# A change to a kernel

A Trainium2 kernel in raw Bass. Each change is traced through the code before it is run; then its result is given, and at the end why.

## The inputs

From the reference program:

~~~python
kernel_name = 'mk_seq_preln_d1_jaxref_r4_a006e2'
~~~

The reference program's inputs, by name, type and shape:

~~~text
L0_attn_x: float32 [2, 2048, 256]
L0_attn_wq: float32 [256, 256]
L0_attn_bq: float32 [256]
L0_attn_wk: float32 [256, 256]
L0_attn_bk: float32 [256]
L0_attn_wv: float32 [256, 256]
L0_attn_bv: float32 [256]
L0_attn_wo: float32 [256, 256]
L0_attn_bo: float32 [256]
L0_attn_w3d: float32 [3, 256]
L0_attn_b3d: float32 [3]
L0_ffn_gate_w: float32 [8, 256]
L0_ffn_gate_bias: float32 [8]
L0_ffn_w1: float32 [8, 256, 256]
L0_ffn_w3: float32 [8, 256, 256]
L0_ffn_w2: float32 [8, 256, 256]
L0_ffn_sw1: float32 [512, 256]
L0_ffn_sw3: float32 [512, 256]
L0_ffn_sw2: float32 [256, 512]
~~~

## The kernel

This version passes the check below. Parts that the changes do not touch are left out, as marked.

~~~python
import concourse.bass as bass
from concourse import mybir
from contextlib import ExitStack
P = 128
NB, S, D = 2, 2048, 256
NT = NB * S // P
TB = S // P
GT = 4
GB = TB // GT
KC = D // P
MW = D + 4
# ... lines 12 to 19 stand in the diff
NS = 512
MC = NS // P
NSLOT = NT * TOPK + NX - 1
N_CHOSEN = 21
RW = D + 6
# ... lines 25 to 32 left out
i32 = mybir.dt.int32
# ... lines 34 to 36 left out
AX = mybir.AxisListType
# ... lines 38 to 41 left out
def attention_and_experts(nc, x, wv, bv, woT, bo, w3dT, b3d, gateT, gate_bias, wT, sw13T, sw2T, out):
    x_v = x.rearrange("b (t p) d -> p (b t) d", p=P)
    out_v = out.rearrange("b (t p) d -> p (b t) d", p=P)
    xs = nc.dram_tensor("slots_in", (NSLOT * P, RW), f32, kind="Internal").ap()
    ys = nc.dram_tensor("token_out", ((TOPK * NT + NSLOT) * P, D), f32, kind="Internal").ap()
# ... lines 47 to 49 left out
    X = outer.enter_context(nc.sbuf_tensor("X", [P, NT, RW], f32))
    st1 = outer.enter_context(nc.sbuf_tensor("st1", [P, NT, 6], f32))
    with ExitStack() as ctx:
        def sb(name, shape, dt=f32):
            return ctx.enter_context(nc.sbuf_tensor(name, shape, dt))
        def sem(name):
            return ctx.enter_context(nc.semaphore(name))
        w3_raw = sb("w3_raw", [P, KC, MW - D])
        mean_of = sb("mean_of", [P, P])
        wst = sb("wst", [P, KC, 6])
        wmv = sb("wmv", [P, KC, 2])
        M_hi = sb("M_hi", [P, KC, MW], f32r)
        M_lo = sb("M_lo", [P, KC, MW], f32r)
        bv_col = sb("bv_col", [P, KC])
        bv_all = sb("bv_all", [P, KC, P])
# ... lines 65 to 71 stand in the diff
        no_row = sb("no_row", [P, NSLOT])
        one_zero = sb("one_zero", [P, TB, 2])
        st = sb("st", [P, TB, 6])
        mv = sb("mv", [P, TB, 2])
        std = sb("std", [P, TB])
        rstd = sb("rstd", [P, TB])
# ... lines 78 to 94 stand in the diff
        QT = sb("QT", [P, S], f32r)
        KTh = sb("KTh", [P, S], f32r)
        KTl = sb("KTl", [P, S], f32r)
        E = sb("E", [P, TRI])
        rden = sb("rden", [P, GT])
        with ExitStack() as first:
            def early(name, shape):
# ... lines 102 to 115 stand in the diff
        s_zero = sem("s_zero")
        s_wv = sem("s_wv")
        s_wo = sem("s_wo")
        s_w3 = sem("s_w3")
        s_bcol = sem("s_bcol")
        s_b3 = sem("s_b3")
        s_bo = sem("s_bo")
# ... lines 123 to 125 left out
        s_w3m = sem("s_w3m")
        s_w3c = sem("s_w3c")
        s_Mps = sem("s_Mps")
        s_const = sem("s_const")
        s_cps = sem("s_cps")
        s_bv = sem("s_bv")
        s_shift = sem("s_shift")
# ... lines 133 to 135 left out
        s_st = sem("s_st")
# ... lines 137 to 139 left out
        s_T = sem("s_T")
        s_xth = sem("s_xth")
        s_xtl = sem("s_xtl")
        s_vps = [sem(f"s_vps{i}") for i in range(2)]
        s_voh = sem("s_voh")
        s_pos = sem("s_pos")
# ... lines 146 to 154 stand in the diff
        s_dist = sem("s_dist")
        s_exp = sem("s_exp")
        s_eh = sem("s_eh")
        s_eh_act = sem("s_eh_act")
# ... lines 159 to 164 left out
        def off(kt):
            return sum(S - P * k for k in range(kt))
        def block_of(Q, kt):
            q0 = max(P * kt, GT * P * Q)
            w = GT * P * (Q + 1) - q0
            at = off(kt) + q0 - P * kt
            return E[:, at:at + w], q0, w
        blocks = [(Q, kt) for Q in range(GB) for kt in range(GT * Q + GT)]
        NBLK = len(blocks)
        halves = [range(0, GB // 2), range(GB // 2, GB)]
        sq_blocks = [(Q, kt) for half in halves for kt in range(GT * half[-1] + GT)
                     for Q in range(max(kt // GT, half[0]), half[-1] + 1)]
        N_HI_POOL = blocks.index((halves[1][0], 0))
# ... lines 178 to 183 stand in the diff
        @block.sync
        def _(sp):
            for b in range(NB):
                for g in range(GB):
                    n = b * GB + g
                    if b > 0:
                        sp.wait_ge(s_x[g], 16 * b)
                    sp.dma_start(X[:, n * GT:(n + 1) * GT, 0:D], x_v[:, n * GT:(n + 1) * GT, :]).then_inc(s_x[g], 16)
            sp.wait_ge(s_const, 11)
            for i in range(0, NSLOT, 9):
                w = min(9, NSLOT - i)
                sp.dma_start(xs_p[:, i:i + w, :], blank[:, :].unsqueeze(1).to_broadcast([P, w, RW]))\
                  .then_inc(s_zero, 16)
            sp.wait_ge(s_zero, 128)
            sp.dma_start(xs_p[:, :, HOME:HOME + 1], no_row[:, :].unsqueeze(2), allow_slow_non_contiguous=True)\
              .then_inc(s_zero, 16)
            sp.wait_ge(s_zero, 144)
# ... lines 201 to 207 stand in the diff
            pool.memset(one_zero[:, :, 0], 1.0).then_inc(s_const, 1)
            pool.memset(one_zero[:, :, 1], 0.0).then_inc(s_const, 1)
            pool.memset(blank[:, :], 0.0).then_inc(s_const, 1)
            pool.iota(no_row[:, :], pattern=[[P, NSLOT]], base=TOPK * NT * P, channel_multiplier=1,
                      allow_small_or_imprecise_dtypes=True).then_inc(s_const, 1)
            pool.wait_ge(s_const, 9)
            pool.memset(blank[:, FIRST:FIRST + 1], -1.0).then_inc(s_const, 1)
            pool.affine_select(out=ident[:, :], in_=ident[:, :], compare_op=ALU.not_equal, fill=1.0, base=0,
                               pattern=[[-1, P]], channel_multiplier=1).then_inc(s_const, 1)
# ... lines 217 to 224 stand in the diff
                            .then_inc(s_xc, 1)
                def diagonal(kt):
                    blk = E[:, off(kt):off(kt) + P]
                    pool.wait_ge(s_e2, b * NBLK + sq_blocks.index((kt // GT, kt)) + 1 + NQ)
                    pool.affine_select(out=blk, in_=blk, compare_op=ALU.is_ge, fill=1.0e30, base=0,
                                       pattern=[[1, P]], channel_multiplier=-1).then_inc(s_diag, 1)
                    pool.wait_ge(s_diag, 2 * (b * TB + kt) + 1)
                    pool.affine_select(out=blk, in_=blk, compare_op=ALU.not_equal, fill=0.0, base=0,
                                       pattern=[[1, P]], channel_multiplier=-1).then_inc(s_diag, 1)
                def high_part(n):
                    blk, _, w = block_of(*blocks[n])
                    pool.wait_ge(s_exp, b * NBLK + n + 1)
# ... lines 237 to 248 stand in the diff
                    diagonal(kt)
                for n in range(NE, N_HI_POOL):
                    high_part(n)
        @block.scalar
        def _(act):
            act.dma_start(wv_raw[:, :, :], wv.rearrange("(c p) n -> p c n", c=KC)).then_inc(s_wv, 16)
            act.dma_start(woT_raw[:, :, :], woT.rearrange("(c p) n -> p c n", c=KC)).then_inc(s_wo, 16)
            act.dma_start(w3_raw[:, :, 0:3], w3dT.rearrange("(c p) n -> p c n", c=KC)).then_inc(s_w3, 16)
            act.dma_start(bv_col[:, :], bv.rearrange("(c p) -> p c", c=KC), allow_slow_non_contiguous=True)\
               .then_inc(s_bcol, 16)
            act.dma_start(b3_all[:, :], b3d.rearrange("(a n) -> a n", a=1).to_broadcast([P, 3])).then_inc(s_b3, 16)
            act.dma_start(bo_all[:, :], bo.rearrange("(a n) -> a n", a=1).to_broadcast([P, D])).then_inc(s_bo, 16)
            act.wait_ge(s_const, 11)
            for b in range(NB):
                def deviation(g0, n):
                    tiles = slice(g0 * GT, (g0 + n) * GT)
                    act.wait_ge(s_mv, TB * b + (g0 + n) * GT)
                    act.activation(std[:, tiles], mv[:, tiles, 1], ACT.Sqrt, bias=eps_col[:, 0:1]).then_inc(s_std, n)
                def group_hi(g):
# ... lines 268 to 279 stand in the diff
                    if g + 1 < GB:
                        group_hi(g + 1)
                        if b == 0:
                            deviation(g + 1, 1)
                    act.wait_ge(s_rstd, b * GB + g + 1)
                    for j in range(GT):
                        t = g * GT + j
# ... lines 287 to 303 stand in the diff
                    act.wait_ge(s_eb, b * NBLK + n + 1)
                    act.activation(E_hi[:, n % NE, 0:w], blk, ACT.Copy).then_inc(s_eh_act, 1)
                rows = n = 0
# ... lines 307 to 312 stand in the diff
                    rows += GT * half[-1] + GT
                    act.wait_ge(s_dist, b * NROW + rows)
                    for Q in half:
                        for kt in range(GT * Q + GT):
                            blk = block_of(Q, kt)[0]
                            act.activation(blk, blk, ACT.Exp, scale=-SCALE).then_inc(s_exp, 1)
# ... lines 319 to 324 left out
        def _(dve):
            dve.sem_inc(s_xtl, 2 * KC)
            dve.sem_inc(s_vol, GT)
            dve.sem_inc(s_e2, NQ)
            dve.sem_inc(s_x1, 2 * GT)
            def statistics(b, t):
                if t < TB:
                    if t % GT == 0:
                        dve.wait_ge(s_x[t // GT], 16 * b + 16)
                    dve.bn_stats(st[:, t, :], tile_of(X, b * TB + t)).then_inc(s_st, 1)
                if t >= 1:
                    dve.wait_ge(s_st, b * TB + t)
                    dve.bn_aggr(mv[:, t - 1, :], st[:, t - 1, :]).then_inc(s_mv, 1)
            def first_statistics(g):
                for t in range(g * GT, g * GT + GT):
                    if t == g * GT:
                        dve.wait_ge(s_x[g], 16)
                    dve.bn_stats(st[:, t, :], tile_of(X, t)).then_inc(s_st, 1)
                for t in range(g * GT, g * GT + GT):
                    dve.wait_ge(s_st, t + 1)
                    dve.bn_aggr(mv[:, t, :], st[:, t, :]).then_inc(s_mv, 1)
            def over_std(b, g0, n):
                tiles = slice(g0 * GT, (g0 + n) * GT)
                dve.wait_ge(s_std, b * GB + g0 + n)
                dve.reciprocal(rstd[:, tiles], std[:, tiles]).then_inc(s_rstd, n)
            def group_lo(b, g):
                for c in range(KC):
                    dve.wait_ge(s_xth, KC * (b * GB + g) + c + 1)
                    dve.tensor_tensor(XT_lo[:, g % 2, c, :], T_ps[g % 2][c][:, :],
                                      XT_hi[:, g % 2, c, :].bitcast(f32), ALU.subtract).then_inc(s_xtl, 1)
            dve.wait_ge(s_const, 11)
# ... lines 356 to 362 left out
            for c in range(KC):
                dve.wait_ge(s_wmv, c + 1)
                dve.tensor_scalar(wv_raw[:, c, :], wv_raw[:, c, :], wmv[:, c, 0:1], None, ALU.subtract)\
                   .then_inc(s_wc, 1)
            first_statistics(0)
# ... lines 368 to 376 stand in the diff
            first_statistics(1)
            for c in range(KC):
                dve.wait_ge(s_chi, c + 1)
# ... lines 380 to 385 stand in the diff
                        first_statistics(g + 1)
                    if g + 1 < GB:
                        group_lo(b, g + 1)
                        if b == 0:
                            over_std(0, g + 1, 1)
                    if b == 0 and g == 0:
                        dve.wait_ge(s_b3, 16)
                    dve.wait_ge(s_rstd, b * GB + g + 1)
                    for j in range(GT):
                        t = g * GT + j
                        dve.wait_ge(s_voh, b * TB + t + 1)
                        dve.scalar_tensor_tensor(out=pos[:, t, :], in0=V_ps[j][:, D:D + 3], scalar=rstd[:, t:t + 1],
                                                 in1=b3_all[:, :], op0=ALU.mult, op1=ALU.add).then_inc(s_pos, 1)
# ... lines 399 to 465 stand in the diff
                    dve.tensor_scalar(blk, Q_ps[n % NQ][:, 0:w], 0.0, None, ALU.max).then_inc(s_e2, 1)
                def finish(Q, j):
                    t = b * TB + GT * Q + j
                    n = GT * Q + j
                    if j < GT - 1:
                        dve.wait_ge(s_acc, b * (GT - 1) * GB + (GT - 1) * Q + j + 1)
                    else:
                        dve.wait_ge(s_eb, b * NBLK + blocks.index((Q, GT * Q + j)) + 1 + NE)
                    dve.reciprocal(rden[:, j:j + 1], O_ps[Q % 2][j][:, D:D + 1]).then_inc(s_rd, 1)
                    dve.wait_ge(s_rd, b * TB + n + 1)
                    dve.wait_ge(s_xc, t + 1)
                    dve.scalar_tensor_tensor(out=tile_of(X, t), in0=O_ps[Q % 2][j][:, 0:D], scalar=rden[:, j:j + 1],
                                             in1=tile_of(X, t), op0=ALU.mult, op1=ALU.add).then_inc(s_x1, 1)
                    dve.wait_ge(s_x1, t + 1 + 2 * GT)
                    dve.bn_stats(st1[:, t, :], tile_of(X, t))
                def split_lo(n):
                    blk, _, w = block_of(*blocks[n])
# ... lines 483 to 486 left out
                    dve.tensor_tensor(E_lo[:, n % NE, 0:w], blk, E_hi[:, n % NE, 0:w].bitcast(f32),
                                      ALU.subtract).then_inc(s_el, 1)
                for n, (Q, kt) in enumerate(blocks):
                    split_lo(n)
                    if b + 1 < NB and 0 <= n - N_STAT <= TB:
                        statistics(b + 1, n - N_STAT)
                    if Q > 0 and kt < GT - 1:
                        finish(Q - 1, kt)
                        if kt == GT - 2:
                            finish(Q - 1, kt + 1)
                for j in range(GT):
                    finish(GB - 1, j)
                    if b + 1 < NB and j == 1:
                        group_lo(b + 1, 0)
                if b + 1 < NB:
                    over_std(b + 1, 0, GB)
        @block.tensor
        def _(pe):
            pe.sem_inc(s_eb, NE)
            pe.wait_ge(s_const, 11)
            def group_transpose(b, g):
                G = b * GB + g
                pe.wait_ge(s_x[g], 16 * b + 16)
                for c in range(KC):
                    pe.wait_ge(s_xtl, KC * G + c + 1)
                    for j in range(GT):
                        mm = pe.transpose(T_ps[g % 2][c][:, j * P:(j + 1) * P],
                                          X[:, G * GT + j, c * P:(c + 1) * P], ident[:, :])
                    mm.then_inc(s_T, 1)
            def values(b, g, tiles):
                G = b * GB + g
# ... lines 518 to 523 stand in the diff
                        hi, lo = XT_hi[:, g % 2, c, tok], XT_lo[:, g % 2, c, tok]
                        pe.matmul(out, hi, M_hi[:, c, :], start=(c == 0), stop=False)
                        pe.matmul(out, hi, M_lo[:, c, :], start=False, stop=False)
                        mm = pe.matmul(out, lo, M_hi[:, c, :], start=False, stop=(c == KC - 1))
                    mm.then_inc(s_vps[j % 2], 1)
# ... lines 529 to 531 left out
            for ci in range(KC):
                for cd in range(KC):
                    mm = pe.matmul(M_ps[ci][:, 0:D], wv_raw[:, cd, ci * P:(ci + 1) * P], woT_raw[:, cd, :],
                                   start=(cd == 0), stop=(cd == KC - 1))
# ... lines 536 to 549 stand in the diff
                        values(b, 0, range(2))
                        pe.wait_ge(s_x1, b * TB + 2 * GT)
                        group_transpose(b, 1)
                        values(b, 0, range(2, GT))
                    else:
# ... lines 555 to 591 stand in the diff
                        group_transpose(b + 1, 0)
                    pe.wait_ge(s_el, b * NBLK + n + 1)
                    q0 = max(kt, GT * Q)
                    for qt in range(q0, GT * Q + GT):
                        j = qt - GT * Q
                        if kt == 0:
                            pe.wait_ge(s_x1, b * TB + GT * Q + j + 1)
                        cols = slice((qt - q0) * P, (qt - q0 + 1) * P)
                        pe.matmul(O_ps[Q % 2][j][:, 0:D + 2], E_hi[:, n % NE, cols], VO[:, kt, 0:D + 2],
                                  start=(kt == 0), stop=False)
                        pe.matmul(O_ps[Q % 2][j][:, 0:D], E_hi[:, n % NE, cols], VO[:, kt, D + 2:VW],
                                  start=False, stop=False)
                        mm = pe.matmul(O_ps[Q % 2][j][:, 0:D + 2], E_lo[:, n % NE, cols], VO[:, kt, 0:D + 2],
                                       start=False, stop=(kt == qt))
                        if kt == qt and j < GT - 1:
                            mm.then_inc(s_acc, 1)
                    mm.then_inc(s_eb, 1)
    with ExitStack() as ctx:
        def sb(name, shape, dt=f32):
            return ctx.enter_context(nc.sbuf_tensor(name, shape, dt))
        def sem(name):
            return ctx.enter_context(nc.semaphore(name))
        ident = sb("ident2", [P, P])
# ... lines 615 to 644 left out
        before = sb("before", [P, P], bf16)
        ones_b = sb("ones_b", [P, P], bf16)
        one8 = sb("one8", [P, NX])
        n_i = sb("n_i", [P, NX], i32)
        n_j = sb("n_j", [P, NX], i32)
# ... lines 650 to 654 left out
        expert = sb("expert", [P, NSLOT], i32)
        def whole_and_low(name, shape):
            with nc.sbuf_tensor(name + "_raw", shape, f32) as raw:
# ... lines 658 to 663 left out
        with nc.sbuf_tensor("W_hi", [P, KC, NX, 3 * D], f32r) as W_hi:
            with nc.sbuf_tensor("W_raw", [P, KC, NX, 3 * D], f32) as W_raw:
                pass
            with nc.sbuf_tensor("W_lo", [P, KC, NX, 3 * D], f32r) as W_lo:
# ... lines 668 to 670 left out
        with ExitStack() as first:
            def early(name, shape, dt=f32):
                return first.enter_context(nc.sbuf_tensor(name, shape, dt))
            XN = early("XN2", [P, 2, GT, D])
            sg = early("sg", [P, 2, GT * P])
            lgT = sg
            h_hi = early("h_hi", [P, 2, GT * P], f32r)
            with nc.sbuf_tensor("hf", [P, 2, GT * P], f32) as hf:
                pass
            h_lo = early("h_lo", [P, 2, GT * P], f32r)
            XT_hi = early("XT2_hi", [P, 2, KC, GT * P], f32r)
            XT_lo = early("XT2_lo", [P, 2, KC, GT * P], f32r)
        XS = sb("XS", [P, 4, RW])
        XSN = sb("XSN", [P, 2, D])
# ... lines 685 to 692 left out
        bank = [ctx.enter_context(nc.psum_tensor(f"bank{i}", [P, 512], f32)) for i in range(8)]
        TL_ps, L_ps, LT_ps, C_ps = (bank[0:2], bank[2:4]), bank[4:6], bank[6:8], bank[6:8]
        gs_ps = bank[7][:, 256:256 + NX]
        T_ps, G_ps, U_ps, Z_ps = bank[0:2], bank[2:4], bank[4:6], bank[6:8]
        XT_ps, S_ps, HT_ps, Y_ps = bank[0:2], bank[2:4], bank[4:6], bank[6:8]
        s_const = sem("f_const")
# ... lines 699 to 708 left out
        s_T = sem("f_T")
# ... lines 710 to 766 left out
        def _(sp):
# ... lines 768 to 775 left out
            sp.wait_ge(s_T, N_T + KC * HALF)
# ... lines 777 to 790 left out
            for g in range(NG):
                for t in range(g * GT, g * GT + GT):
                    sp.wait_ge(s_y, t + 1)
                    sp.dma_start(out_v[:, t, :], X[:, t, 0:D]).then_inc(s_out, 16)
            sp.wait_ge(s_out, 16 * NT)
        @block.gpsimd
        def _(pool):
            def const(ins):
                ins.then_inc(s_const, 1)
# ... lines 800 to 813 left out
            pool.wait_ge(s_const, 11)
# ... lines 815 to 824 left out
            def scatter(t, k):
                pool.indirect_dma_start(out=xs,
                                        out_offset=bass.IndirectOffsetOnAxis(ap=slot[k][:, t:t + 1], axis=0),
                                        in_=X[:, t, :], in_offset=None).then_inc(s_sc[t // GT], 16)
# ... lines 829 to 839 left out
            def meta_of(i):
# ... lines 841 to 843 left out
                pool.tensor_tensor(home[:, i:i + 1], back[:, i:i + 1], row[:, HOME:HOME + 1], ALU.add).then_inc(s_meta, 1)
# ... lines 845 to 867 left out
        def _(act):
            act.sem_inc(s_ys, 2)
            act.wait_ge(s_const, 13)
            act.wait_ge(s_gate, 32)
            act.activation(gate_hi[:, :, :], gate_raw[:, :, :], ACT.Copy).then_inc(s_whi, 1)
            def logits_hi(G, v):
                for c in range(KC):
                    act.wait_ge(s_T, G * KC + c + 1)
                    act.activation(XT_hi[:, v, c, :], TL_ps[v][c][:, :], ACT.Copy).then_inc(s_xth, 1)
            def logits_copy(G, v):
                act.wait_ge(s_lps, G + 1)
                act.activation(lgT[0:NX, v, :], L_ps[v][0:NX, :], ACT.Copy).then_inc(s_lc, 1)
# ... lines 880 to 882 left out
            act.activation(std[:, :], mv[:, :, 1], ACT.Sqrt, bias=eps_col[:, 0:1]).then_inc(s_std, 1)
# ... lines 884 to 889 left out
            def group_hi(G):
                for c in range(KC):
                    act.wait_ge(s_T, N_T + KC * G + c + 1)
                    act.activation(XT_hi[:, place(G), c, :], T_ps[c][:, :], ACT.Copy).then_inc(s_xth, 1)
# ... lines 894 to 898 left out
            def chunk_hi(n):
# ... lines 900 to 902 left out
                act.activation(h_hi[:, n % 2, :], hf[:, n % 2, :], ACT.Copy).then_inc(s_hh, 1)
            def shared(groups):
                for G in groups:
                    for n in range(MC * G, MC * G + MC):
# ... lines 907 to 910 left out
                        if n < KC * NX:
                            act.activation(W_hi[:, n % KC, n // KC, :], W_raw[:, n % KC, n // KC, :],
                                           ACT.Copy).then_inc(s_wrh, 1)
# ... lines 914 to 950 left out
        def _(dve):
# ... lines 952 to 956 left out
            dve.wait_ge(s_const, 13)
# ... lines 958 to 962 left out
            def logits_lo(G, v):
                for c in range(KC):
                    dve.wait_ge(s_xth, G * KC + c + 1)
                    dve.tensor_tensor(XT_lo[:, v, c, :], TL_ps[v][c][:, :], XT_hi[:, v, c, :].bitcast(f32),
                                      ALU.subtract).then_inc(s_xtl, 1)
# ... lines 968 to 982 left out
            dve.tensor_copy(X[:, :, MEAN], mv[:, :, 0]).then_inc(s_cols, 1)
# ... lines 984 to 999 left out
            step = [0]
            def done(ins):
                step[0] += 1
                ins.then_inc(s_r, 1)
                dve.wait_ge(s_r, step[0])
# ... lines 1005 to 1152 left out
        def _(pe):
# ... lines 1154 to 1158 left out
            def logits_transpose(G, v):
                for c in range(KC):
                    pe.wait_ge(s_xtl, G * KC + c + 1)
                    for j in range(GT):
                        mm = pe.transpose(TL_ps[v][c][:, j * P:(j + 1) * P], X[:, G * GT + j, c * P:(c + 1) * P],
                                          ident[:, :])
                    mm.then_inc(s_T, 1)
            def logits(G, v):
# ... lines 1167 to 1170 left out
                for c in range(KC):
                    mm = three(L_ps[v][0:NX, :], gate_hi[:, c, :], gate_lo[:, c, :], XT_hi[:, v, c, :],
                               XT_lo[:, v, c, :], c == 0, c == KC - 1)
                mm.then_inc(s_lps, 1)
            def turn_logits(v):
                for j in range(GT):
                    mm = pe.transpose(LT_ps[v][:, j * NX:(j + 1) * NX], lgT[0:NX, v, j * P:(j + 1) * P],
# ... lines 1178 to 1182 left out
            for c in range(KC):
                mm = pe.matmul(gs_ps, ones_f[:, :], gate_raw[:, c, :], start=(c == 0), stop=(c == KC - 1))
# ... lines 1185 to 1196 left out
            def group_transpose(G):
                pe.wait_ge(s_xn, N_XN + GT * G + GT)
                for c in range(KC):
                    pe.wait_ge(s_xtl, N_XTL + KC * (G - 1) + c + 1)
                    for j in range(GT):
                        mm = pe.transpose(T_ps[c][:, j * P:(j + 1) * P], XN[:, place(G), j, c * P:(c + 1) * P],
                                          ident[:, :])
                    mm.then_inc(s_T, 1)
            def products(n):
# ... lines 1206 to 1209 left out
                for w, bk, s_ready in ((0, G_ps, s_g), (NS, U_ps, s_u)):
                    rows = slice(w + m * P, w + (m + 1) * P)
                    for c in range(KC):
                        mm = three(bk[n % 2][:, :], sw13_hi[:, c, rows], sw13_lo[:, c, rows],
                                   XT_hi[:, place(G), c, :], XT_lo[:, place(G), c, :], c == 0, c == KC - 1)
                    mm.then_inc(s_ready, 1)
            def outputs(n):
                G, m = n // MC, n % MC
                pe.wait_ge(s_hl, n + 1)
                for j in range(GT):
# ... lines 1220 to 1222 left out
                    mm = three(Z_ps[j // 2][:, (j % 2) * D:(j % 2 + 1) * D], h_hi[:, n % 2, tok],
# ... lines 1224 to 1256 left out
            def transpose_tokens(i, v, slot4, k4):
                pe.wait_ge(s_sn, i + 1)
                pe.wait_ge(s_xsl, i + 1)
                for c in range(KC):
                    mm = pe.transpose(XT_ps[v][:, c * P:(c + 1) * P], XSN[:, i % 2, c * P:(c + 1) * P], ident[:, :])
                mm.then_inc(s_xsT, 1)
            def gate_up(i, v, q):
# ... lines 1264 to 1266 left out
                for c in range(KC):
                    mm = three(S_ps[v][:, :], XST_hi[:, v, c, :], XST_lo[:, v, c, :], w[c][0], w[c][1],
                               c == 0, c == KC - 1)
                mm.then_inc(s_s1, 1)
            def transpose_hidden(i, v):
                pe.wait_ge(s_hr, i + 3)
                pe.wait_ge(s_hTl, i + 1)
                for c in range(KC):
                    mm = pe.transpose(HT_ps[v][:, c * P:(c + 1) * P], hr[:, v, c * P:(c + 1) * P], ident[:, :])
                mm.then_inc(s_hT, 1)
            def down(i, v, q):
# ... lines 1278 to 1280 left out
                for c in range(KC):
                    mm = three(Y_ps[v][:, 0:D], hT_hi[:, v, c, :], hT_lo[:, v, c, :], w[c][0], w[c][1],
# ... lines 1283 to 1322 left out
~~~

## The check

Each version is built for the chip and then run in the instruction-level simulator with its race detector on. The run must end, and the outputs must be finite and agree with the reference within bounds. A version can fail by a data race, a semaphore race, a deadlock, NaN or inf, wrong values, a read of memory that it has not written, or a refusal by the build. The simulator fills memory that was never written with NaN and refuses most reads of bytes that still belong to an earlier tile.

## Change 1, to the kernel above

~~~diff
--- before.py
+++ after.py
@@ -12,8 +12,11 @@
 VW = 2 * D + 2
 TRI = sum(S - P * k for k in range(TB))
 KR = 32
+NR = 2 * KR
+ONE_Q, ONE_K = 27, 29
 NQ = 4
-N_FQ, N_FKH, N_POS = 30, 34, 45
+N_H, N_LH, N_LL, N_FQ, N_POS = 2, 4, 7, 14, 15
+N_ACT, N_DVE = 10, 2
 NE = 8
 NG = NT // GT
 NX, TOPK = 8, 2
@@ -65,7 +68,10 @@
         bo_all = sb("bo_all", [P, D])
         b3_all = sb("b3_all", [P, 3])
         shift = sb("shift", [P, D])
-        one_f = sb("one_f", [1, P])
+        w3_sq = sb("w3_sq", [P, KC, 3])
+        reach = sb("reach", [P, 3])
+        most = sb("most", [P, 2])
+        part = sb("part", [P, 2])
         ident = sb("ident", [P, P])
         eps_col = sb("eps_col", [P, 1])
         blank = sb("blank", [P, RW])
@@ -78,17 +84,15 @@
         VO = sb("VO", [P, TB, VW], f32r)
         pos = sb("pos", [P, TB, 3])
         pmax = sb("pmax", [P, 1])
-        pmax_row = sb("pmax_row", [1, 1])
         pbits = sb("pbits", [P, 1], i32)
         magic = sb("magic", [P, 1])
         hsum = sb("hsum", [P, TB, 3])
-        h = sb("h", [P, TB, 3])
         l = sb("l", [P, TB, 3])
-        lh = sb("lh", [P, TB, 3], f32r)
+        terms = sb("terms", [P, TB, 9])
         t3 = sb("t3", [P, TB, 3])
         t3b = sb("t3b", [P, TB, 3])
-        nrm = sb("nrm", [P, 2, TB])
-        nrm_hi = sb("nrm_hi", [P, 2, TB], f32r)
+        nrm = sb("nrm", [P, TB, 2])
+        nrm2 = sb("nrm2", [P, TB, 2, 2])
         with ExitStack() as first:
             XT_hi = first.enter_context(nc.sbuf_tensor("XT_hi", [P, 2, KC, GT * P], f32r))
             XT_lo = first.enter_context(nc.sbuf_tensor("XT_lo", [P, 2, KC, GT * P], f32r))
@@ -102,14 +106,15 @@
                 return first.enter_context(nc.sbuf_tensor(name, shape, f32))
             wv_raw = early("wv_raw", [P, KC, D])
             woT_raw = early("woT_raw", [P, KC, D])
-            FQ = early("FQ", [P, TB, P])
-            FKh = early("FKh", [P, TB, P])
-            FKl = early("FKl", [P, TB, P])
+            FQ = early("FQ", [P, TB, 2, KR])
+            FK = early("FK", [P, TB, 2, KR])
         E_hi = sb("E_hi", [P, NE, 512], f32r)
         E_lo = sb("E_lo", [P, NE, 512], f32r)
         bank = [ctx.enter_context(nc.psum_tensor(f"a_bank{i}", [P, 512], f32)) for i in range(8)]
         T_ps, V_ps = (bank[0:2], bank[6:8]), bank[2:6]
-        M_ps, c_ps, w3_ps, turn_ps, spread_ps = bank[2:4], bank[4], bank[5], bank[0], bank[1]
+        M_ps = bank[2:4]
+        c_ps, w3_ps, reach_ps = bank[4][:, 0:D], bank[5][:, 0:3], bank[5][:, 4:7]
+        F_ps = bank[4:8]
         O_ps = (bank[0:4], bank[4:8])
         Q_ps = bank[0:4]
         s_x = [sem(f"s_x_group{g}") for g in range(GB)]
@@ -146,9 +151,16 @@
         s_vol = sem("s_vol")
         s_fz = sem("s_fz")
         s_f = sem("s_f")
-        s_pt = sem("s_pt")
+        s_c = sem("s_c")
+        s_w3q = sem("s_w3q")
+        s_rps = sem("s_rps")
+        s_reach = sem("s_reach")
+        s_part = sem("s_part")
+        s_magic = sem("s_magic")
+        s_fka = sem("s_fka")
         s_ft = sem("s_ft")
         s_fr = sem("s_fr")
+        s_frd = sem("s_frd")
         s_q = sem("s_q")
         s_e2 = sem("s_e2")
         s_diag = sem("s_diag")
@@ -178,6 +190,15 @@
         AHEAD = 3
         N_STAT = NBLK - 6 - TB
         NROW = sum(GT * half[-1] + GT for half in halves)
+        TURNS = [("Q", 0), ("K", 0), ("Q", 1), ("K", 1), ("Q", 2), ("Q", 3), ("K", 2), ("K", 3)]
+        N_FIRST = 3
+        BY_DVE = (0, 2)
+        def copied_by_act(n):
+            return sum(2 if TURNS[m][0] == "K" else 1 for m in range(n) if m not in BY_DVE)
+        def copied_by_dve(n):
+            return sum(m in BY_DVE for m in range(n))
+        def columns(g):
+            return slice(g * GT * P, (g + 1) * GT * P)
         def row_of(half, kt):
             q0, q1 = max(P * kt, GT * P * half[0]), GT * P * (half[-1] + 1)
             return E[:, off(kt) + q0 - P * kt:off(kt) + q1 - P * kt]
@@ -201,7 +222,7 @@
         @block.gpsimd
         def _(pool):
             pool.memset(ident[:, :], 0.0).then_inc(s_const, 1)
-            pool.memset(one_f[:, :], 1.0).then_inc(s_const, 1)
+            pool.memset(part[:, :], 0.0).then_inc(s_const, 1)
             pool.memset(eps_col[:, :], EPS).then_inc(s_const, 1)
             pool.memset(mean_of[:, :], 1.0 / D).then_inc(s_const, 1)
             pool.memset(w3_raw[:, :, 3:MW - D], 0.0).then_inc(s_const, 1)
@@ -217,8 +238,15 @@
             for b in range(NB):
                 if b > 0:
                     pool.wait_ge(s_eb, b * NBLK + NE)
-                for F in (FQ, FKh, FKl):
-                    pool.memset(F[:, :, :], 0.0).then_inc(s_fz, 1)
+                for F, at in ((FQ, ONE_Q), (FK, ONE_K)):
+                    pool.memset(F[:, :, :, :], 0.0).then_inc(s_fz, 1)
+                    pool.wait_ge(s_fz, 4 * b + (2 if F is FQ else 4) - 1)
+                    pool.memset(F[:, :, :, at:at + 2], 1.0).then_inc(s_fz, 1)
+                if b == 0:
+                    pool.wait_ge(s_fz, 4)
+                    pool.memset(part[0:KR, 0:1], 1.0).then_inc(s_part, 1)
+                    pool.memset(part[KR:NR, 1:2], 1.0).then_inc(s_part, 1)
+                    pool.wait_ge(s_part, 2)
                 def add_shift(tiles):
                     for t in tiles:
                         pool.tensor_tensor(tile_of(X, b * TB + t), tile_of(X, b * TB + t), shift[:, :], ALU.add)\
@@ -237,12 +265,17 @@
                     pool.wait_ge(s_eb, b * NBLK + n + 1)
                     pool.tensor_copy(E_hi[:, n % NE, 0:w], blk).then_inc(s_eh, 1)
                 half = GT * len(halves[0])
-                pool.wait_ge(s_f, N_POS * (b + 1))
-                pool.wait_ge(s_shift, 1)
-                add_shift(range(TB - GT))
+                if b == 0:
+                    pool.wait_ge(s_c, 1)
+                    pool.wait_ge(s_bo, 16)
+                    pool.tensor_tensor(shift[:, :], shift[:, :], bo_all[:, :], ALU.add).then_inc(s_shift, 1)
+                    pool.wait_ge(s_shift, 1)
+                pool.wait_ge(s_st, TB * (b + 1))
+                for g in range(GB):
+                    pool.wait_ge(s_T, KC * ((b * GB + g) + 1))
+                    add_shift(range(g * GT, g * GT + GT))
                 for kt in range(half):
                     diagonal(kt)
-                add_shift(range(TB - GT, TB))
                 for n in range(NE):
                     high_part(n)
                 for kt in range(half, TB):
@@ -268,12 +301,21 @@
                     for c in range(KC):
                         act.wait_ge(s_T, KC * (b * GB + g) + c + 1)
                         act.activation(XT_hi[:, g % 2, c, :], T_ps[g % 2][c][:, :], ACT.Copy).then_inc(s_xth, 1)
+                if b == 0:
+                    act.wait_ge(s_bcol, 16)
+                    for c in range(KC):
+                        act.activation(bv_all[:, c, :], bv_col[:, c:c + 1].to_broadcast([P, P]), ACT.Copy)\
+                           .then_inc(s_bv, 1)
                 group_hi(0)
                 if b == 0:
                     deviation(0, 1)
                     for c in range(KC):
                         act.wait_ge(s_Mps, c + 1)
                         act.activation(M_hi[:, c, 0:D], M_ps[c][:, 0:D], ACT.Copy).then_inc(s_chi, 1)
+                    act.wait_ge(s_cps, 1)
+                    act.activation(shift[:, :], c_ps, ACT.Copy).then_inc(s_c, 1)
+                    act.wait_ge(s_rps, 1)
+                    act.activation(reach[:, :], reach_ps, ACT.Sqrt, scale=float(D * D)).then_inc(s_reach, 1)
                 else:
                     deviation(0, GB)
                 for g in range(GB):
@@ -287,17 +329,33 @@
                         act.wait_ge(s_vps[j % 2], 2 * (b * GB + g) + j // 2 + 1)
                         act.activation(VO[:, t, 0:D], V_ps[j][:, 0:D], ACT.Copy, scale=rstd[:, t:t + 1])\
                            .then_inc(s_voh, 1)
-                if b == 0:
-                    act.wait_ge(s_bcol, 16)
-                    for c in range(KC):
-                        act.activation(bv_all[:, c, :], bv_col[:, c:c + 1].to_broadcast([P, P]), ACT.Copy)\
-                           .then_inc(s_bv, 1)
-                for k, dst in enumerate((QT, KTh, KTl)):
-                    for g in range(GB):
-                        n = GB * k + g
-                        act.wait_ge(s_ft, 3 * GB * b + n + 1)
-                        act.activation(dst[:, g * 512:(g + 1) * 512], Q_ps[n % 4][:, :], ACT.Copy)\
-                           .then_inc(s_fr, 1)
+                def key_terms(at, n, src):
+                    act.activation(FK[:, :, 1, at:at + 3 * n].rearrange("p t (a c) -> p t a c", a=n),
+                                   terms[:, :, src:src + 3].unsqueeze(2).to_broadcast([P, TB, n, 3]),
+                                   ACT.Copy, scale=-2.0).then_inc(s_fka, 1)
+                act.wait_ge(s_fz, 4 * (b + 1))
+                act.wait_ge(s_f, N_POS * b + N_H)
+                act.activation(FK[:, :, 0, 0:3], terms[:, :, 0:3], ACT.Copy, scale=-2.0).then_inc(s_fka, 1)
+                act.activation(FQ[:, :, 0, 0:3], terms[:, :, 0:3], ACT.Copy).then_inc(s_fka, 1)
+                key_terms(3, 2, 0)
+                act.wait_ge(s_f, N_POS * b + N_LH)
+                key_terms(9, 3, 3)
+                act.wait_ge(s_f, N_POS * b + N_LL)
+                key_terms(18, 3, 6)
+                act.wait_ge(s_part, 2)
+                def turn_out(n):
+                    kind, g = TURNS[n]
+                    act.wait_ge(s_ft, len(TURNS) * b + n + 1)
+                    if kind == "Q":
+                        act.activation(QT[0:NR, columns(g)], F_ps[n % 4][0:NR, :], ACT.Copy).then_inc(s_fr, 1)
+                    else:
+                        act.activation(KTh[0:NR, columns(g)], F_ps[n % 4][0:NR, :], ACT.Copy,
+                                       scale=part[0:NR, 0:1]).then_inc(s_fr, 1)
+                        act.activation(KTl[0:NR, columns(g)], F_ps[n % 4][0:NR, :], ACT.Copy,
+                                       scale=part[0:NR, 1:2]).then_inc(s_fr, 1)
+                for n in range(N_FIRST):
+                    if n not in BY_DVE:
+                        turn_out(n)
                 def high_part(n):
                     blk, _, w = block_of(*blocks[n])
                     act.wait_ge(s_exp, b * NBLK + n + 1)
@@ -307,6 +365,8 @@
                 for half in halves:
                     for kt in range(GT * half[-1] + GT):
                         row = row_of(half, kt)
+                        if rows == 0 and N_FIRST + kt < len(TURNS):
+                            turn_out(N_FIRST + kt)
                         act.wait_ge(s_e2, b * NBLK + sq_blocks.index((half[-1], kt)) + 1 + NQ)
                         act.wait_ge(s_diag, 2 * (b * TB + kt) + 2)
                         act.activation(row, row, ACT.Sqrt).then_inc(s_dist, 1)
@@ -368,9 +428,10 @@
             group_lo(0, 0)
             dve.wait_ge(s_w3m, 1)
             dve.tensor_tensor(w3_raw[:, :, 0:3], w3_raw[:, :, 0:3],
-                              w3_ps[:, 0:3].unsqueeze(1).to_broadcast([P, KC, 3]), ALU.subtract).then_inc(s_w3c, 1)
+                              w3_ps.unsqueeze(1).to_broadcast([P, KC, 3]), ALU.subtract).then_inc(s_w3c, 1)
             dve.wait_ge(s_w3c, 1)
             dve.tensor_copy(M_hi[:, :, D:MW], w3_raw[:, :, :]).then_inc(s_w3c, 1)
+            dve.tensor_tensor(w3_sq[:, :, :], w3_raw[:, :, 0:3], w3_raw[:, :, 0:3], ALU.mult).then_inc(s_w3q, 1)
             dve.wait_ge(s_w3c, 2)
             dve.tensor_tensor(M_lo[:, :, D:MW], w3_raw[:, :, :], M_hi[:, :, D:MW].bitcast(f32), ALU.subtract)\
                .then_inc(s_M, 1)
@@ -380,6 +441,20 @@
                 dve.tensor_tensor(M_lo[:, c, 0:D], M_ps[c][:, 0:D], M_hi[:, c, 0:D].bitcast(f32), ALU.subtract)\
                    .then_inc(s_M, 1)
             over_std(0, 0, 1)
+            def scale_of_positions():
+                dve.wait_ge(s_reach, 1)
+                dve.wait_ge(s_b3, 16)
+                dve.tensor_reduce(most[:, 0:1], reach[:, :], AX.X, ALU.max).then_inc(s_magic, 1)
+                dve.tensor_reduce(most[:, 1:2], b3_all[:, :], AX.X, ALU.max, apply_absolute_value=True)\
+                   .then_inc(s_magic, 1)
+                dve.wait_ge(s_magic, 2)
+                dve.tensor_tensor(pmax[:, :], most[:, 0:1], most[:, 1:2], ALU.add).then_inc(s_magic, 1)
+                dve.wait_ge(s_magic, 3)
+                dve.tensor_scalar(pbits[:, :], pmax[:, :].bitcast(i32), 0x7F800000, None, ALU.bitwise_and)\
+                   .then_inc(s_magic, 1)
+                dve.wait_ge(s_magic, 4)
+                dve.tensor_scalar(magic[:, :], pbits[:, :].bitcast(f32), 1.5 * 2.0 ** 14, None, ALU.mult)\
+                   .then_inc(s_magic, 1)
             for b in range(NB):
                 for g in range(GB):
                     if b == 0 and 1 < g + 1 < GB:
@@ -399,67 +474,55 @@
                         dve.scalar_tensor_tensor(out=VO[:, t, D + 2:VW], in0=V_ps[j][:, 0:D], scalar=rstd[:, t:t + 1],
                                                  in1=VO[:, t, 0:D].bitcast(f32), op0=ALU.mult,
                                                  op1=ALU.subtract).then_inc(s_vol, 1)
+                    if b == 0 and g == 1:
+                        scale_of_positions()
                 step = [0]
                 def put(ins):
                     step[0] += 1
                     ins.then_inc(s_f, 1)
-                def done(ins):
-                    put(ins)
-                    dve.wait_ge(s_f, N_POS * b + step[0])
+                def after(n):
+                    dve.wait_ge(s_f, N_POS * b + n)
                 dve.wait_ge(s_pos, TB * b + TB)
-                put(dve.tensor_reduce(pmax[:, :], pos[:, :, :].rearrange("p t c -> p (t c)"), AX.X, ALU.max,
-                                      apply_absolute_value=True))
-                dve.wait_ge(s_pt, 2 * b + 1)
-                put(dve.tensor_reduce(pmax_row[:, :], turn_ps[0:1, 0:P], AX.X, ALU.max))
-                dve.wait_ge(s_pt, 2 * b + 2)
-                done(dve.tensor_copy(pmax[:, :], spread_ps[:, 0:1]))
-                done(dve.tensor_scalar(pbits[:, :], pmax[:, :].bitcast(i32), 0x7F800000, None, ALU.bitwise_and))
-                done(dve.tensor_scalar(magic[:, :], pbits[:, :].bitcast(f32), 1.5 * 2.0 ** 14, None, ALU.mult))
-                done(dve.tensor_scalar(hsum[:, :, :], pos[:, :, :], magic[:, 0:1], None, ALU.add))
-                done(dve.tensor_scalar(h[:, :, :], hsum[:, :, :], magic[:, 0:1], None, ALU.subtract))
-                done(dve.tensor_tensor(l[:, :, :], pos[:, :, :], h[:, :, :], ALU.subtract))
-                put(dve.tensor_copy(lh[:, :, :], l[:, :, :]))
-                put(dve.tensor_tensor(t3[:, :, :], h[:, :, :], h[:, :, :], ALU.mult))
-                done(dve.scalar_tensor_tensor(out=t3b[:, :, :], in0=h[:, :, :], scalar=2.0, in1=l[:, :, :],
-                                              op0=ALU.mult, op1=ALU.add))
-                put(dve.tensor_reduce(nrm[:, 0, :], t3[:, :, :], AX.X, ALU.add))
-                done(dve.tensor_tensor(t3b[:, :, :], t3b[:, :, :], l[:, :, :], ALU.mult))
-                done(dve.tensor_reduce(nrm[:, 1, :], t3b[:, :, :], AX.X, ALU.add))
-                done(dve.tensor_copy(nrm_hi[:, :, :], nrm[:, :, :]))
-                dve.wait_ge(s_fz, 3 * (b + 1))
-                lhf = lh[:, :, :].bitcast(f32)
-                ll = FQ[:, :, KR + 3:KR + 6]
-                put(dve.tensor_tensor(ll, l[:, :, :], lhf, ALU.subtract))
-                n_ll = step[0]
-                def norms(k, F, at):
-                    put(dve.tensor_copy(F[:, :, at], nrm_hi[:, k, :].bitcast(f32)))
-                    put(dve.tensor_tensor(F[:, :, at + 1], nrm[:, k, :], nrm_hi[:, k, :].bitcast(f32), ALU.subtract))
-                put(dve.tensor_copy(FQ[:, :, 0:3], h[:, :, :]))
-                put(dve.memset(FQ[:, :, 3:5], 1.0))
-                put(dve.memset(FQ[:, :, KR + 24:KR + 26], 1.0))
-                norms(0, FQ, 5)
-                norms(1, FQ, KR + 26)
-                for k, src in ((0, lhf), (6, h[:, :, :]), (9, h[:, :, :]), (12, lhf), (15, lhf)):
-                    put(dve.tensor_copy(FQ[:, :, KR + k:KR + k + 3], src))
-                dve.wait_ge(s_f, N_POS * b + n_ll)
-                for k in (18, 21):
-                    put(dve.tensor_copy(FQ[:, :, KR + k:KR + k + 3], ll))
+                dve.wait_ge(s_magic, 5)
+                dve.wait_ge(s_fka, 5 * b)
+                put(dve.tensor_scalar(hsum[:, :, :], pos[:, :, :], magic[:, 0:1], None, ALU.add))
+                after(1)
+                h, lh, ll = (terms[:, :, k:k + 3] for k in (0, 3, 6))
+                put(dve.tensor_scalar(h, hsum[:, :, :], magic[:, 0:1], None, ALU.subtract))
+                assert step[0] == N_H
+                after(2)
+                put(dve.tensor_tensor(l[:, :, :], pos[:, :, :], h, ALU.subtract))
+                after(3)
+                put(dve.tensor_copy(lh.bitcast(f32r), l[:, :, :]))
+                assert step[0] == N_LH
+                put(dve.tensor_tensor(t3[:, :, :], h, h, ALU.mult))
+                put(dve.scalar_tensor_tensor(out=t3b[:, :, :], in0=h, scalar=2.0, in1=l[:, :, :],
+                                             op0=ALU.mult, op1=ALU.add))
+                after(4)
+                put(dve.tensor_tensor(ll, l[:, :, :], lh, ALU.subtract))
+                assert step[0] == N_LL
+                after(5)
+                put(dve.tensor_reduce(nrm[:, :, 0], t3[:, :, :], AX.X, ALU.add))
+                after(6)
+                put(dve.tensor_tensor(t3b[:, :, :], t3b[:, :, :], l[:, :, :], ALU.mult))
+                after(9)
+                put(dve.tensor_reduce(nrm[:, :, 1], t3b[:, :, :], AX.X, ALU.add))
+                dve.wait_ge(s_fz, 4 * (b + 1))
+                after(7)
+                put(dve.tensor_copy(FQ[:, :, 1, 0:27].rearrange("p t (a c) -> p t a c", a=3),
+                                    terms[:, :, :].unsqueeze(2).to_broadcast([P, TB, 3, 9])))
+                after(10)
+                put(dve.tensor_copy(nrm2[:, :, :, 0].bitcast(f32r), nrm[:, :, :]))
+                after(12)
+                put(dve.tensor_tensor(nrm2[:, :, :, 1], nrm[:, :, :], nrm2[:, :, :, 0], ALU.subtract))
+                after(13)
+                put(dve.tensor_copy(FQ[:, :, :, ONE_K:ONE_K + 2], nrm2[:, :, :, :]))
                 assert step[0] == N_FQ
-                put(dve.memset(FKh[:, :, 5:7], 1.0))
-                norms(0, FKh, 3)
-                put(dve.tensor_scalar(FKh[:, :, 0:3], h[:, :, :], -2.0, None, ALU.mult))
-                assert step[0] == N_FKH
-                put(dve.memset(FKl[:, :, KR + 26:KR + 28], 1.0))
-                norms(1, FKl, KR + 24)
-                for k, src in ((0, h[:, :, :]), (3, h[:, :, :]), (6, lhf), (12, lhf), (18, lhf)):
-                    put(dve.tensor_scalar(FKl[:, :, KR + k:KR + k + 3], src, -2.0, None, ALU.mult))
-                for k in (9, 15, 21):
-                    put(dve.tensor_scalar(FKl[:, :, KR + k:KR + k + 3], ll, -2.0, None, ALU.mult))
+                put(dve.tensor_copy(FK[:, :, :, ONE_Q:ONE_Q + 2], nrm2[:, :, :, :]))
                 assert step[0] == N_POS
-                if b == 0:
-                    dve.wait_ge(s_cps, 1)
-                    dve.wait_ge(s_bo, 16)
-                    dve.tensor_tensor(shift[:, :], c_ps[:, 0:D], bo_all[:, :], ALU.add).then_inc(s_shift, 1)
+                for n in BY_DVE:
+                    dve.wait_ge(s_ft, len(TURNS) * b + n + 1)
+                    dve.tensor_copy(QT[0:NR, columns(TURNS[n][1])], F_ps[n % 4][0:NR, :]).then_inc(s_frd, 1)
                 for n, (Q, kt) in enumerate(sq_blocks):
                     blk, _, w = block_of(Q, kt)
                     dve.wait_ge(s_q, b * NBLK + n + 1)
@@ -518,6 +581,10 @@
                 pe.wait_ge(s_xtl, KC * G + 3 * KC)
                 for j in tiles:
                     pe.wait_ge(s_vol, GT * G + j + 1)
+                    if G == 0 and j == 2:
+                        pe.wait_ge(s_c, 1)
+                    if G == 0 and j == 3:
+                        pe.wait_ge(s_reach, 1)
                     tok = slice(j * P, (j + 1) * P)
                     out = V_ps[j][:, 0:MW]
                     for c in range(KC):
@@ -536,14 +603,23 @@
                 mm.then_inc(s_Mps, 1)
             pe.wait_ge(s_w3, 16)
             for c in range(KC):
-                mm = pe.matmul(w3_ps[:, 0:3], mean_of[:, :], w3_raw[:, c, 0:3], start=(c == 0), stop=(c == KC - 1))
+                mm = pe.matmul(w3_ps, mean_of[:, :], w3_raw[:, c, 0:3], start=(c == 0), stop=(c == KC - 1))
             mm.then_inc(s_w3m, 1)
+            pe.wait_ge(s_bv, KC)
+            for cd in range(KC):
+                mm = pe.matmul(c_ps, bv_all[:, cd, :], woT_raw[:, cd, :], start=(cd == 0), stop=(cd == KC - 1))
+            mm.then_inc(s_cps, 1)
             for b in range(NB):
                 for g in range(GB):
                     if b == 0:
                         if g + 1 < GB:
                             group_transpose(0, g + 1)
                         if g == 0:
+                            pe.wait_ge(s_w3q, 1)
+                            for c in range(KC):
+                                mm = pe.matmul(reach_ps, mean_of[:, :], w3_sq[:, c, :],
+                                               start=(c == 0), stop=(c == KC - 1))
+                            mm.then_inc(s_rps, 1)
                             pe.wait_ge(s_M, 4)
                         values(0, g, range(GT))
                     elif g == 0:
@@ -555,37 +631,36 @@
                         if g + 1 < GB:
                             group_transpose(b, g + 1)
                         values(b, g, range(GT))
-                pe.wait_ge(s_f, N_POS * b + 1)
                 pe.wait_ge(s_vol, GT * GB * b + GT * GB + GT)
-                pe.transpose(turn_ps[0:1, 0:P], pmax[:, :], ident[:, :]).then_inc(s_pt, 1)
-                pe.wait_ge(s_f, N_POS * b + 2)
-                pe.matmul(spread_ps[:, 0:1], one_f[:, :], pmax_row[:, :], start=True, stop=True).then_inc(s_pt, 1)
-                if b == 0:
-                    pe.wait_ge(s_bv, KC)
-                    for cd in range(KC):
-                        mm = pe.matmul(c_ps[:, 0:D], bv_all[:, cd, :], woT_raw[:, cd, :],
-                                       start=(cd == 0), stop=(cd == KC - 1))
-                    mm.then_inc(s_cps, 1)
-                for k, (F, ready) in enumerate(((FQ, N_FQ), (FKh, N_FKH), (FKl, N_POS))):
-                    pe.wait_ge(s_f, N_POS * b + ready)
-                    for g in range(GB):
-                        n = GB * k + g
-                        if n >= 4:
-                            pe.wait_ge(s_fr, 3 * GB * b + n - 3)
-                        for j in range(GT):
-                            mm = pe.transpose(Q_ps[n % 4][:, j * P:(j + 1) * P], F[:, g * GT + j, :],
-                                              ident[:, :])
-                        mm.then_inc(s_ft, 1)
-                pe.wait_ge(s_fr, 3 * GB * b + 3 * GB)
+                def copied(n):
+                    pe.wait_ge(s_fr, N_ACT * b + copied_by_act(n))
+                    pe.wait_ge(s_frd, N_DVE * b + copied_by_dve(n))
+                def turn(n):
+                    kind, g = TURNS[n]
+                    pe.wait_ge(s_f, N_POS * b + (N_FQ if kind == "Q" else N_POS))
+                    pe.wait_ge(s_fka, 5 * b + 5)
+                    if n >= 4:
+                        copied(n - 3)
+                    F = FQ if kind == "Q" else FK
+                    for j in range(GT):
+                        mm = pe.transpose(F_ps[n % 4][0:NR, j * P:(j + 1) * P],
+                                          F[:, g * GT + j, :, :].rearrange("p a n -> p (a n)"), ident[:, :])
+                    mm.then_inc(s_ft, 1)
+                for n in range(N_FIRST):
+                    turn(n)
+                first = len(halves[0])
+                need = {(0, 0): 2, (1, 0): 3, (1, GT): 4, (2, 0): 6, (2, 2 * GT): 7, (3, 3 * GT): 8}
                 for n, (Q, kt) in enumerate(sq_blocks):
+                    if (Q, kt) in need:
+                        copied(need[Q, kt])
                     _, q0, w = block_of(Q, kt)
                     pe.wait_ge(s_e2, b * NBLK + n + 1)
                     key = slice(kt * P, (kt + 1) * P)
-                    pe.matmul(Q_ps[n % NQ][:, 0:w], KTh[:, key], QT[:, q0:q0 + w], start=True, stop=False)
-                    pe.matmul(Q_ps[n % NQ][:, 0:w], KTl[:, key], QT[:, q0:q0 + w], start=False, stop=True)\
+                    pe.matmul(Q_ps[n % NQ][:, 0:w], KTh[0:NR, key], QT[0:NR, q0:q0 + w], start=True, stop=False)
+                    pe.matmul(Q_ps[n % NQ][:, 0:w], KTl[0:NR, key], QT[0:NR, q0:q0 + w], start=False, stop=True)\
                       .then_inc(s_q, 1)
-                if b == 0:
-                    pe.wait_ge(s_shift, 1)
+                    if Q == first - 1 and N_FIRST + kt < len(TURNS):
+                        turn(N_FIRST + kt)
                 for n, (Q, kt) in enumerate(blocks):
                     if b + 1 < NB and n == NBLK - 1:
                         pe.wait_ge(s_x1, b * TB + 2 * GT + GT * (GB - 1))
~~~

### Trace

1. The diff, in order.
- Constants: NR=64, ONE_Q=27, ONE_K=29; new milestones N_H..N_POS; N_ACT=10, N_DVE=2.
- Buffers: `w3_sq`, `reach`, `most`, `part`, `terms`, `nrm2` added; `one_f`, `pmax_row`, `h`, `lh`, `nrm_hi` removed; FQ and FK become [P,16,2,32].
- Banks: `c_ps` bank 4, `w3_ps` and `reach_ps` bank 5, `F_ps` banks 4 to 7.
- Semaphores s_c, s_w3q, s_rps, s_reach, s_part, s_magic, s_fka, s_frd; helpers TURNS, `copied_by_act`, `copied_by_dve`.
- Pool: ones columns, `part`, final `shift`, earlier `add_shift`.
- ACT: bias broadcast first, c and reach copies, key terms, `turn_out`.
- DVE: `w3_sq`, `scale_of_positions`, a 15-step chain, two QT copies.
- PE: c and reach matmuls early, 64-row turns interleaved with squared distances.

2. Layout. FQ and FK take 16*64*4 = 4096 bytes each, where three 8192-byte buffers stood. With two raw weights of 2048 bytes, the early set is 12288 bytes and lies under E_hi (16384 bytes). The new small buffers take slightly less than the removed `one_f`, `pmax_row`, `h`, `lh` and `nrm_hi` gave up, so the space needed does not grow. `part` replaces `one_f` in the s_const count, so 9 and 11 still hold.

3. Pool start. For b=0: FQ memset gives s_fz 1, wait 4*0+2-1=1, ones 2, FK memset 3, wait 3, ones 4. For b=1 the waits are 5 and 7, the total 8. The second `part` memsets follow `pool.wait_ge(s_const, 9)`, which needs the full zero memset complete, as the Trainium skill's GPSIMD page asks when another core's bytes might matter. Partition starts 0 and 32 are ordinary. The b=1 memset waits `s_eb` at NBLK+NE, meaning all b=0 blocks have read E_hi.

4. Early matmuls. PE waits `s_bv` KC; ACT raises it before `group_hi(0)` and needs only s_const and s_bcol, so no cycle. `c_ps` is bank 4, which is V_ps[2]; `values` waits `s_c` at j==2. `reach_ps` is bank 5, which is V_ps[3]; j==3 waits `s_reach`. Could the reach matmul meet DVE's read of `w3_ps` in bank 5? PE waits `s_w3q`, incremented by an instruction issued after `dve.wait_ge(s_w3c, 1)`, so that read has completed. Its start flag clears bits of a finished group, not data. `w3_sq` also reads completed `w3_raw`.

5. Cycle through reach? ACT waits Mps, cps, rps. PE reaches rps after `group_transpose(0, 1)`, whose s_xtl waits are 3 and 4, met by the initial 4. DVE reaches w3q after `group_lo(0, 0)`, which needs ACT's `group_hi(0)`, already issued. The chain ends. The fourth s_M increment stands in left-out lines; its wait value is unchanged and the printed three are kept.

6. Magic. mean_of * w3_sq gives S/D on every partition; sqrt(D*D*S/D) = sqrt(D*S), a Cauchy bound for a normalised row. Adding max |b3| bounds pos. s_magic steps 1,2 | 3 | 4 | 5 each have a wait before the dependent read, which the same-engine warning on the Vector page requires. The bound can be several times the true maximum: h then keeps fewer bits, but l, lh and ll keep the remainder and h*h stays small-integer exact. Accuracy loss is slight.

7. DVE chain. Counts: hsum 1, h 2 (N_H), l 3, lh 4 (N_LH), t3 5, t3b 6, ll 7 (N_LL), nrm0 8, t3b*l 9, nrm1 10, FQ copy 11, nrm2 hi 12, lo 13, FQ norms 14, FK norms 15. Reads: l after 2, lh and t3b after 3, ll after 4, nrm0 after 5, step 9 after 6, nrm1 after 9, FQ after 7, hi after 10, lo after 12, norms after 13. All producers are covered. For b=1, overwriting `terms` waits `s_fka` 5, all ACT reads of b=0.

8. ACT terms. s_fka receives 2 direct copies and 3 `key_terms`, so 5 per batch; `turn` waits 5b+5. ACT writes FQ half 0 columns 0:3; DVE writes half 1 columns 0:27 and both 29:31; pool's ones are 27:29. FK: half 0 0:3, half 1 3:9, 9:18, 18:27, norms 27:29, ones 29:31. No overlaps. Access patterns have three free dims at most besides the partition.

9. Algebra. FQ half 1 is (h,lh,ll) three times. FK is zero at 0:3, h at 3:9, lh at 9:18, ll at 18:27, times -2. Products are all nine pairs except h*h, which half 0 supplies. Norm columns pair with ones both ways. nrm2's third index picks the half, as FQ's does. The zeroed gaps keep NaN out.

10. Turned copies. `part` column 0 is 1 on rows 0:32 and 0 on 32:64; column 1 the reverse. So KTh+KTl reproduces the 64-row key. Matmuls read rows 0:64 only, all written. ACT scale is a [64,1] pointer on the same partitions.

11. Turn counts. ACT copies K0 (2), K1 (2), Q2, Q3 (1 each), K2, K3 (2 each): 10. DVE copies Q0, Q1: 2. `turn(n)` for n≥4 waits `copied(n-3)`, which covers turn n-4 in the same bank. PE issues turns 3 to 7 after (1,0) to (1,4). Needs: (0,0) asks Q0,K0; (1,0) adds Q1; (1,4) K1; (2,0) Q2,Q3; (2,8) K2; (3,12) K3. Each first use in sq_blocks order is that key, except that Q3 is first used one block after its key, at (3,0).

12. Can interleaving deadlock? ACT row 0 first waits s_ft 4, issued after (1,0), which needs e2 of 2, initially 4. Turn 7 needs copied(4): turn_out(3), done at kt=0. (1,4) asks the same. DVE e2 waits only s_q. Pool diagonals wait on e2 and on add_shift, whose s_st and s_T come before. ACT's rows wait on these, with no back edge into PE turns already needed.

13. Banks at the turns. F_ps 4 to 7 against V_ps 4,5: `pe.wait_ge(s_vol, ...)` covers all 16 tiles, and vol follows voh and pos. T_ps 6,7 were released by s_xtl in `values`. For b=1, O_ps in 4 to 7 is read by finish; PE waits `s_x1` at 24 before `group_transpose(b, 1)`. O_ps[1] of b writes banks 4 to 7 after copied(8) at (3,12). Q_ps in 0 to 3 is separate, released by the s_e2 and s_el waits.

14. Overlays. Is QT, which lies over XT_hi, written too early? DVE waits s_ft, from PE work after all `values`; the tensor page gives matmuls in-order completion. E_hi over FQ/FK: high parts wait s_exp, raised after ACT's `turn_out(7)` waited s_ft 8, so every F read is done.

15. add_shift changes X. Readers of the old X are bn_stats (s_st 16(b+1)) and transposes (s_T KC*(G+1)), both waited per batch or group. `finish` waits s_xc in tile order, still 16 per batch. `shift` is written by ACT, waited via s_c, then summed under s_bo and s_shift. PE's dropped s_shift wait guarded c_ps, now covered by s_c.

16. Build legality. `lh.bitcast(f32r)` and `nrm2[:, :, :, 0].bitcast(f32r)` keep the element size; neither feeds a matmul. The Trainium skill does not say how the builder treats a stepped bitcast, a small residual doubt. PE transposes write [64,128] from [128,64], matching dtypes.

17. No fault is found. The riskiest new access is the reuse of F_ps banks and QT/KT columns amid distance matmuls, closed by `copied(n - 3)` and `copied(need[Q, kt])`. The forecast is a pass.

Verdict before the run: it passes the check (chance of passing: 84 in 100).

### Result

The version passed the check. It also gave the right result on a Trainium2 chip.

## Why change 1 passed

A near version failed with a data race:

~~~text
PsumBankConflict: PSUM bank conflict (core 0): DVE READ(a_bank5) and the earlier PE WRITE(a_bank5) both use PSUM bank 5, partitions 0-31, and nothing orders them: the earlier instruction is PE instruction #18 and engine DVE is only synchronized with PE instructions through #14.
Prior Instruction I-1936 :  PE Matmult out=[dt.float32@a_bank5_set+264:[[512, 128], [1, 128]]] in=[dt.float32@woT_raw_set+384:[[512, 128], [1, 128]], dt.float32@bv_all_set+128:[[256, 128], [1, 128]]] start_tensor_calc=False stop_tensor_calc=True tile_size=(128, 128) tile_position=(0, 0)  update:S[s_cps]++1
[cut]
~~~

From that version to this one (the hunks that bear on the fault; 9 others are left out):

~~~diff
--- before.py
+++ after.py
@@ -114,6 +114,5 @@
         T_ps, V_ps = (bank[0:2], bank[6:8]), bank[2:6]
         M_ps = bank[2:4]
-        c_ps = [bank[4 + k][:, 264:264 + P] for k in range(2)]
-        w3_ps, reach_ps = bank[5][:, 400:403], bank[5][:, 404:407]
+        c_ps, w3_ps, reach_ps = bank[4][:, 0:D], bank[5][:, 0:3], bank[5][:, 4:7]
         F_ps = bank[4:8]
         O_ps = (bank[0:4], bank[4:8])
@@ -307,4 +313,6 @@
                         act.wait_ge(s_Mps, c + 1)
                         act.activation(M_hi[:, c, 0:D], M_ps[c][:, 0:D], ACT.Copy).then_inc(s_chi, 1)
+                    act.wait_ge(s_cps, 1)
+                    act.activation(shift[:, :], c_ps, ACT.Copy).then_inc(s_c, 1)
                     act.wait_ge(s_rps, 1)
                     act.activation(reach[:, :], reach_ps, ACT.Sqrt, scale=float(D * D)).then_inc(s_reach, 1)
@@ -583,4 +582,8 @@
                 for j in tiles:
                     pe.wait_ge(s_vol, GT * G + j + 1)
+                    if G == 0 and j == 2:
+                        pe.wait_ge(s_c, 1)
+                    if G == 0 and j == 3:
+                        pe.wait_ge(s_reach, 1)
                     tok = slice(j * P, (j + 1) * P)
                     out = V_ps[j][:, 0:MW]
@@ -604,13 +607,7 @@
             mm.then_inc(s_w3m, 1)
             pe.wait_ge(s_bv, KC)
-            for k in range(2):
-                for cd in range(KC):
-                    mm = pe.matmul(c_ps[k], bv_all[:, cd, :], woT_raw[:, cd, k * P:(k + 1) * P],
-                                   start=(cd == 0), stop=(cd == KC - 1))
+            for cd in range(KC):
+                mm = pe.matmul(c_ps, bv_all[:, cd, :], woT_raw[:, cd, :], start=(cd == 0), stop=(cd == KC - 1))
             mm.then_inc(s_cps, 1)
-            pe.wait_ge(s_w3q, 1)
-            for c in range(KC):
-                mm = pe.matmul(reach_ps, mean_of[:, :], w3_sq[:, c, :], start=(c == 0), stop=(c == KC - 1))
-            mm.then_inc(s_rps, 1)
             for b in range(NB):
                 for g in range(GB):
@@ -619,4 +616,9 @@
                             group_transpose(0, g + 1)
                         if g == 0:
+                            pe.wait_ge(s_w3q, 1)
+                            for c in range(KC):
+                                mm = pe.matmul(reach_ps, mean_of[:, :], w3_sq[:, c, :],
+                                               start=(c == 0), stop=(c == KC - 1))
+                            mm.then_inc(s_rps, 1)
                             pe.wait_ge(s_M, 4)
                         values(0, g, range(GT))
~~~

The easiest place to break is bank 5 during set-up. DVE reads `w3_ps` there after only `dve.wait_ge(s_w3m, 1)`, while PE goes straight on to the bias matmuls behind `s_bv`, which ACT can raise without DVE. This version keeps those matmuls in bank 4: `c_ps, w3_ps, reach_ps = bank[4][:, 0:D], bank[5][:, 0:3], bank[5][:, 4:7]`. The next PE write to bank 5, the reach matmul, stands behind `pe.wait_ge(s_w3q, 1)`; DVE raises that semaphore after waiting `s_w3c` for the reading subtract. Later tenants are held by `s_c` at j == 2 and `s_reach` at j == 3.

The near version had `bank[4 + k][:, 264:264 + P]`, so c_ps[1] shared bank 5 with `w3_ps`. The message names PE #18, a write at a_bank5+264 that updates s_cps, with DVE synchronized only through #14. That fits 8 transposes, 4 products for M and 2 for `w3_ps`, then 4 bias matmuls. The message prints only the PE side, but #14 is by this count the matmul that raises `s_w3m`, and the only DVE read of bank 5 that follows that wait and no later one on PE is the `w3_ps` subtract. Different columns do not help: the rule, from the message and the PSUM page of the Trainium skill, is that two engines on one bank and quadrant must be ordered.

The trace in hindsight. The forecast was right. Step 4 decided it: it placed `c_ps` in bank 4 and closed the reach matmul against DVE's read of `w3_ps` with `s_w3q`. It did not ask about the bias matmul and that read, though its bank number answers this. Step 17 ranked the F_ps reuse as riskiest, a place the near run does not touch. The build settles step 16's doubt over the stepped bitcast, and the value check shows that the accuracy loss of step 6 stays within the bounds, though not how large it is. Step 5 left the fourth `s_M` increment to left-out lines.

To carry over. When set-up matmuls move earlier or share a PSUM bank, list every other engine's read of that bank, whatever its columns, and find the wait that orders each before the new write.
